# Gated cross-attention layer followed by an expert-choice mixture-of-experts feed-forward

A Trainium2 kernel in raw Bass, and a series of changes to it. Each change is traced through the code, then its result is given.

At the checked shape NQ is 8, and Q, QB and NC are 4. Attention runs as a hand-synchronised pipeline over the NQ quarters: the tensor engine turns, scores and weighs, Activation does statistics and exponentials, Pool does masks and normalisation, DVE does the residual and the routing logits, and SP moves the rows. A search of STEPS pieces then chooses CAP tokens per expert, chosen rows are gathered, and the expert loop runs split high and low matmuls, Gelu and an accumulating scatter. The buffers weights, hf, raw1 and raw2 are allocated after the early buffers are released. Semaphore waits order engines, DMAs and reused bytes; attention_over waits for all logits and all transfers out of x1 and xn2.

## The inputs

The reference program's inputs, by name, type and shape:

~~~text
x: float32 [2, 2048, 512]
ctx_1024: float32 [2, 77, 512]
mask_BxSxS2_ik0: int32 [2, 2048, 77]
g_xattn: float32 [1]
g_ffn: float32 [1]
L0_xattn_Wq: float32 [512, 512]
L0_xattn_bq: float32 [512]
L0_xattn_Wk: float32 [512, 512]
L0_xattn_bk: float32 [512]
L0_xattn_Wv: float32 [512, 512]
L0_xattn_bv: float32 [512]
L0_xattn_Wo: float32 [512, 512]
L0_xattn_bo: float32 [512]
L0_ffn_gate_w: float32 [8, 512]
L0_ffn_w1: float32 [8, 512, 2048]
L0_ffn_w2: float32 [8, 2048, 512]
~~~

## The kernel

This version passes the check below. Parts that the changes do not touch are left out, as marked.

~~~python
from contextlib import ExitStack
import numpy as np
import concourse.bass as bass
from concourse import mybir
F32 = mybir.dt.float32
F32R = mybir.dt.float32r
BF16 = mybir.dt.bfloat16
I32 = mybir.dt.int32
U32 = mybir.dt.uint32
ALU = mybir.AluOpType
ACT = mybir.ActivationFunctionType
AX = mybir.AxisListType
P = 128
BANK = 512
EPS = 1e-5
MASKED = -1.0e30
BITS = 30
BITS_PER_STEP = 3
CANDS = 2 ** BITS_PER_STEP - 1
STEPS = BITS // BITS_PER_STEP
def wait(eng, sem, value):
    if not isinstance(value, int) or value > 0:
        eng.wait_ge(sem, value)
class Tally:
    def __init__(self, sem):
        self.sem, self.n = sem, 0
    def mark(self, ins):
        ins.then_inc(self.sem, 1)
        self.n += 1
        return self.n
def flamingo_layer(nc, x, ctx_in, mask, g_xattn, g_ffn, Wq, bq, Wk, bk, Wv, bv, Wo, bo, gate_w, w1, w2, out):
    B, S, D = x.shape
    J = ctx_in.shape[1]
    E, _, F = w1.shape
    CAP = 2 * S // E
    KD = D // P
    KF = F // P
    TB = S // P
    NT = B * TB
    Q = 4
    NQ = NT // Q
    QB = NQ // B
    NC = CAP // P
    G = B * E
    BJ = B * J
    JE = J + E
    NV = 5
    SCALE = float(D) ** -0.5
# ... lines 49 to 52 left out
    xn_rows = [nc.dram_tensor(f"xn_rows{b}", [S, D], F32, kind="Internal").ap() for b in range(B)]
# ... lines 54 to 58 left out
    with whole:
        def sem(name):
            return whole.enter_context(nc.semaphore(name))
        def keep(name, shape, dt):
            return whole.enter_context(nc.sbuf_tensor(name, shape, dt))
        bank = [whole.enter_context(nc.psum_tensor(f"bank{i}", [P, BANK], F32)) for i in range(8)]
# ... lines 65 to 73 left out
        def choice(name, dt, shape=(P, TB, E)):
            return chooser.enter_context(nc.sbuf_tensor(name, list(shape), dt))
# ... lines 76 to 106 left out
        def first(name, shape, dt, stack=early):
            return stack.enter_context(nc.sbuf_tensor(name, shape, dt))
        with early:
# ... lines 110 to 128 left out
            xn2 = first("xn2", [P, 2, Q, D], F32)
            sc = first("sc", [P, 2, Q, J], F32)
            ex = first("ex", [P, 2, Q, J], F32)
            gates_raw = first("gates_raw", [P, 2], F32)
            qkc = first("qkc", [P, KD, B, JE], F32)
            cb = first("cb", [P, B, J], F32)
            vo = first("vo", [P, B, D], F32)
            vg = first("vg", [P, B, E], F32)
            mask_i = first("mask_i", [P, NT, J], I32)
            mflag = first("mflag", [P, Q, J], F32)
            mbias = first("mbias", [P, 2, Q, J], F32)
            eT = first("eT", [P, 2, Q * P], F32)
            spare = first("spare", [P, Q, D], BF16)
            xsum = first("xsum", [P, 2, Q], F32)
            xmean = first("xmean", [P, 2, Q], F32)
            xvar = first("xvar", [P, 2, Q], F32)
            st2 = first("st2", [P, Q, 6], F32)
            mv2 = first("mv2", [P, 2, Q, 2], F32)
            norm1 = first("norm1", [P, 2, 2, Q], F32)
            norm2 = first("norm2", [P, 2, 4, Q], F32)
            powers = first("powers", [P, Q], F32)
            smax = first("smax", [P, 2, Q], F32)
            smaxn = first("smaxn", [P, 2, Q], F32)
            rsum = first("rsum", [P, 2, Q], F32)
            rinv = first("rinv", [P, 2, Q], F32)
            xg1 = first("xg1", [P, 2, Q, E], F32)
            lg1 = first("lg1", [P, 2, Q, E], F32)
            vrow_i = first("vrow_i", [P, NT], I32)
            vpar_i = first("vpar_i", [P, 1], I32)
            iota_i = first("iota_i", [P, P], I32)
            x_s = first("x_s", [P, 3, Q, D], F32)
        weights = keep("weights", [P, KF, 4, D], F32R)
        W1_HIGH, W1_LOW, W2_HIGH, W2_LOW = range(4)
        hf = keep("hf", [P, 2, CAP], F32)
        hh = keep("hh", [P, 2, CAP], F32R)
        hl = keep("hl", [P, 2, CAP], F32R)
        raw1 = keep("raw1", [P, 2, KD, P], F32)
        raw2 = keep("raw2", [P, 2, D], F32)
        consts = sem("consts")
        pool_start = sem("pool_start")
# ... lines 169 to 244 left out
        BC = 3 * KD
# ... lines 246 to 251 left out
        def prep_pe(pe):
            pe.wait_ge(consts, 1)
            for n, (name, i, after) in enumerate(steps):
# ... lines 255 to 258 left out
                if n >= 2:
                    pe.wait_ge(prep_act if n % 2 == 0 else prep_dve, n // 2)
                if after is not None:
                    wait_evacuated(pe, after)
# ... lines 263 to 371 left out
                last.then_inc(mine, 1)
        turns = []
        for it in range(NQ + 1):
            turns += [("x", it, i) for i in range(Q) if it < NQ]
            turns += [("e", it - 1, 0)] if it >= 1 else []
            turns += [("s", it, 0)] if it < NQ else []
        turn_at = {t: n for n, t in enumerate(turns)}
        T_BANKS = (2, 3, 4)
        O_BANKS = (bank[0], bank[1])
        VG_BANK, SC_BANK, CHOICE_BANK = bank[5], bank[6], bank[7]
        CHOOSE_FROM, PLACES = QB + 1, 4
        def turn_bank(turn):
            return bank[T_BANKS[turn_at[turn] % 3]]
        def pe_bank_free(pe, turn):
            wait(pe, turn_out, turn_at[turn] - 2)
        def attention_pe(pe, between):
            for it in range(NQ + 1):
                q = it
                if q < NQ:
# ... lines 391 to 426 left out
                for i in range(Q):
                    q = it - 1
                    if q >= 0:
                        b = q // QB
                        if i == 0:
                            if q == 0:
                                wait_evacuated(pe, len(steps) - 1)
                            pe.wait_ge(turn_out, turn_at["e", q, 0] + 1)
                            wait(pe, logit_out, q)
                        n = Q * q + i
                        wait(pe, added, n - 1)
                        pe.matmul(O_BANKS[n % 2][:, :], eT[:, q % 2, i * P:(i + 1) * P], vo[:, b, :],
                                  start=True, stop=True).then_inc(weighed, 1)
# ... lines 440 to 444 left out
                    if i == 0 and q < NQ:
                        pe.wait_ge(turn_out, turn_at["s", q, 0] + 1)
                        wait(pe, sc_ready, q)
                        for t in range(Q):
                            last = pe.transpose(SC_BANK[:, t * JE:(t + 1) * JE], sT[:, q % 2, t * P:(t + 1) * P],
                                                ident[0:JE, 0:JE])
                        last.then_inc(scored, 1)
            for it, place in ((NQ, 2), (NQ, 3), (NQ + 1, 0), (NQ + 1, 1), (NQ + 1, 2), (NQ + 1, 3)):
                between(it, place)
        def attention_act(act):
            def sums(q):
                act.wait_ge(x_in[q % 3], 16 * (q // 3 + 1))
                wait(act, stats1, q)
                for i in range(Q):
                    last = act.activation(spare[:, i, :], x_s[:, q % 3, i, :], ACT.Copy,
                                          accum_out=xsum[:, q % 2, i:i + 1])
                last.then_inc(x_summed, 1)
                act.wait_ge(x_summed, q + 1)
                act.activation(xmean[:, q % 2, :], xsum[:, q % 2, :], ACT.Copy, scale=-1.0 / D).then_inc(mean_ready, 1)
            def squares(q):
                act.wait_ge(mean_ready, q + 1)
                wait(act, normed1, q - 1)
                for i in range(Q):
                    last = act.activation(spare[:, i, :], x_s[:, q % 3, i, :], ACT.Square,
                                          bias=xmean[:, q % 2, i:i + 1], accum_out=xvar[:, q % 2, i:i + 1])
                last.then_inc(stats1, 1)
            sums(0)
            for it in range(NQ + 1):
                q = it
                if q < NQ:
                    for i in range(Q):
                        act.wait_ge(turned, turn_at["x", q, i] + 1)
                        if q >= 2:
                            act.wait_ge(turned, turn_at["s", q - 2, 0] + 1)
                        act.activation(xT[:, q % 2, :, i * P:(i + 1) * P],
                                       turn_bank(("x", q, i))[:, :].rearrange("p (k t) -> p k t", k=KD), ACT.Copy)\
                           .then_inc(turn_out, 1)
                q = it - 1
                if q >= 0:
                    act.wait_ge(turned, turn_at["e", q, 0] + 1)
                    wait(act, routed, q - 1)
                    act.wait_ge(consts, 3)
                    act.activation(eT[0:J, q % 2, :], turn_bank(("e", q, 0))[0:J, :], ACT.Copy).then_inc(turn_out, 1)
                if it == NQ:
                    for f in range(2):
                        weight_high_act(act, 0, f)
                q = it
                if q < NQ:
                    squares(q)
                    act.wait_ge(turned, turn_at["s", q, 0] + 1)
                    wait(act, scored, q - 1)
                    act.activation(sT[:, q % 2, :], turn_bank(("s", q, 0))[0:JE, :], ACT.Copy).then_inc(turn_out, 1)
                    if q + 1 < NQ:
                        sums(q + 1)
                    act.wait_ge(smax_ready, q + 1)
                    if q >= 2:
                        act.wait_ge(turned, turn_at["e", q - 2, 0] + 1)
                        act.wait_ge(added, Q * (q - 1))
                    for i in range(Q):
                        last = act.activation(ex[:, q % 2, i, :], sc[:, q % 2, i, :], ACT.Exp,
                                              bias=smaxn[:, q % 2, i:i + 1], accum_out=rsum[:, q % 2, i:i + 1])
                    last.then_inc(exped, 1)
                if it == CHOOSE_FROM:
                    choice_act(act, 0)
        def attention_pool(pool):
            own = Tally(pool_own)
            def first_deviations(q):
                s = q % 2
                pool.wait_ge(stats1, q + 1)
                own.mark(pool.tensor_scalar(norm1[:, s, 0, :], xvar[:, s, :], 1.0 / D, EPS, ALU.mult, ALU.add))
                pool.wait_ge(pool_own, own.n)
                pool.tensor_tensor(norm1[:, s, 1, :], norm1[:, s, 0, :], powers[:, :], ALU.pow).then_inc(normed1, 1)
            def second_deviations(q):
                mv, nm, s = mv2, norm2, q % 2
                own.mark(pool.tensor_scalar(nm[:, s, 0, :], mv[:, s, :, 1], EPS, None, ALU.add))
                own.mark(pool.tensor_scalar(nm[:, s, 1, :], mv[:, s, :, 0], -1.0, None, ALU.mult))
                pool.wait_ge(pool_own, own.n)
                pool.tensor_tensor(nm[:, s, 2, :], nm[:, s, 0, :], powers[:, :], ALU.pow).then_inc(deviated2, 1)
                pool.wait_ge(deviated2, q + 1)
                own.mark(pool.tensor_tensor(nm[:, s, 3, :], nm[:, s, 1, :], nm[:, s, 2, :], ALU.mult))
                pool.wait_ge(pool_own, own.n)
            def mask_biases(q):
                if q == 0:
                    pool.wait_ge(mask_in, 16)
                    pool.wait_ge(prep_dve, 5)
                wait(pool, sc_ready, q - 1)
                wait(pool, mask_ready, q)
                own.mark(pool.tensor_scalar(mflag[:, :, :], mask_i[:, Q * q:Q * q + Q, :], 0.0, MASKED,
                                            ALU.is_equal, ALU.mult))
                pool.wait_ge(pool_own, own.n)
                pool.tensor_tensor(mbias[:, q % 2, :, :], mflag[:, :, :],
                                   cb[:, q // QB, :].unsqueeze(1).to_broadcast([P, Q, J]), ALU.add)\
                    .then_inc(mask_ready, 1)
            mask_biases(0)
            first_deviations(0)
            for it in range(NQ + 1):
                if it + 1 < NQ:
                    mask_biases(it + 1)
                if it == NQ:
                    for f in range(2):
                        weight_low_pool(pool, 0, f)
                    for c in range(NC):
                        gather_pool(pool, 0, 0, c)
                if it == 0:
                    first_deviations(1)
                q = it - 1
                if q >= 0:
                    pool.wait_ge(stats2, q + 1)
                    if q >= 2:
                        pool.wait_ge(logit_out, q - 1)
                        pool.wait_ge(xn_out[q % 2], 16 * (q // 2))
                    second_deviations(q)
                    for i in range(Q):
                        if i == Q // 2 and it + 1 < NQ:
                            first_deviations(it + 1)
                        pool.tensor_scalar(xn2[:, q % 2, i, :], x1[:, q % 2, i, :], norm2[:, q % 2, 2, i:i + 1],
                                           norm2[:, q % 2, 3, i:i + 1], ALU.mult, ALU.add).then_inc(normed2, 1)
        def attention_dve(dve, own, between):
            def step(ins):
                own.mark(ins)
                dve.wait_ge(dve_own, own.n)
            def logits_out(q):
                s = q % 2
                dve.wait_ge(routed, q + 1)
# ... lines 569 to 572 left out
                dve.tensor_tensor(logits[:, q // QB, (q % QB) * Q:(q % QB) * Q + Q, :], lg1[:, 1, :, :],
                                  norm2[:, s, 2, :].unsqueeze(2).to_broadcast([P, Q, E]), ALU.mult)\
                   .then_inc(logit_out, 1)
            def weigh(q, i):
                n = Q * q + i
                if i == 0:
                    dve.wait_ge(exped, q + 1)
                    step(dve.reciprocal(rinv[:, q % 2, :], rsum[:, q % 2, :]))
                    if q >= 2:
                        dve.wait_ge(x1_out[q % 2], 16 * (q // 2))
                        dve.wait_ge(normed2, Q * (q - 1))
                dve.wait_ge(weighed, n + 1)
                dve.scalar_tensor_tensor(out=x1[:, q % 2, i, :], in0=O_BANKS[n % 2][:, :],
                                         scalar=rinv[:, q % 2, i:i + 1], in1=x_s[:, q % 3, i, :],
                                         op0=ALU.mult, op1=ALU.add).then_inc(added, 1)
            for it in range(NQ + 1):
                for place in (0, 1):
                    between(it, place)
                if it >= 2:
                    logits_out(it - 2)
                if 0 <= it - 1 < NQ:
                    weigh(it - 1, 0)
                q = it
                if q < NQ:
                    bk = SC_BANK[:, 0:Q * JE].rearrange("p (i j) -> p i j", i=Q)
                    dve.wait_ge(scored, q + 1)
                    dve.wait_ge(normed1, q + 1)
                    dve.wait_ge(mask_ready, q + 1)
# ... lines 601 to 603 left out
                    for i in range(Q):
                        last = dve.scalar_tensor_tensor(out=sc[:, q % 2, i, :], in0=bk[:, i, 0:J],
                                                        scalar=norm1[:, q % 2, 1, i:i + 1],
                                                        in1=mbias[:, q % 2, i, :], op0=ALU.mult, op1=ALU.add)
                        own.mark(last) if i < Q - 1 else last.then_inc(sc_ready, 1)
                    dve.wait_ge(sc_ready, q + 1)
                    dve.wait_ge(dve_own, own.n)
                    step(dve.tensor_reduce(smax[:, q % 2, :], sc[:, q % 2, :, :], AX.X, ALU.max))
                    dve.tensor_scalar(smaxn[:, q % 2, :], smax[:, q % 2, :], -1.0, None, ALU.mult)\
                       .then_inc(smax_ready, 1)
                q = it - 1
                if 0 <= q < NQ:
                    for i in range(1, Q):
                        weigh(q, i)
                between(it, 2)
                if it == NQ:
                    hot_dve(dve, 0, 0, 0)
                    slots_dve(dve, 0, 0, 0)
                if 0 <= q < NQ:
                    if q >= 1:
                        dve.wait_ge(stats2, q)
                    for i in range(Q):
                        dve.wait_ge(added, Q * q + i + 1)
                        own.mark(dve.bn_stats(st2[:, i, :], x1[:, q % 2, i, :]))
                    dve.wait_ge(dve_own, own.n)
                    for i in range(Q):
                        last = dve.bn_aggr(mv2[:, q % 2, i, :], st2[:, i, :])
                        own.mark(last) if i < Q - 1 else last.then_inc(stats2, 1)
                between(it, 3)
            for c in (0, 1):
                split_tokens_dve(dve, 0, 0, c)
            logits_out(NQ - 1)
        def attention_over(eng):
            eng.wait_ge(logit_out, NQ)
            for i in range(2):
                eng.wait_ge(x1_out[i], 16 * (NQ // 2))
                eng.wait_ge(xn_out[i], 16 * (NQ // 2))
        NE = TB * E
        N_PIECES = STEPS + 3
        def flat(t):
            return t[:, :, :].rearrange("p t e -> p (t e)")
        def over_tiles(t):
            return t.unsqueeze(1).to_broadcast([P, TB, E])
        def tile_counts(dve, dst, flags):
            with nc.allow_low_precision(reason="counts up to 16"):
                return dve.tensor_reduce(dst, flags, AX.X, ALU.add)
        def choice_act(act, b):
            act.wait_ge(pdiff, b + 1)
            act.activation(flat(pexp), flat(prob), ACT.Exp).then_inc(pexped, 1)
        def choice_start_dve(dve, own, b):
            dve.wait_ge(logit_out, QB * (b + 1))
            lg = logits[:, b, :, :]
            own.mark(dve.tensor_reduce(pstat[:, 0, :], lg, AX.X, ALU.max))
            dve.wait_ge(dve_own, own.n)
            dve.tensor_tensor(prob[:, :, :], lg, pstat[:, 0, :].unsqueeze(2).to_broadcast([P, TB, E]),
                              ALU.subtract).then_inc(pdiff, 1)
        def choice_dve(dve, own, b, piece):
            def step(ins):
                own.mark(ins)
                dve.wait_ge(dve_own, own.n)
            if b == 0 and piece == 0:
                choice_start_dve(dve, own, 0)
            if piece == 0:
                own.mark(dve.memset(found[:, 0, CANDS, :], 0.0))
                dve.wait_ge(pexped, b + 1)
                step(dve.tensor_reduce(pstat[:, 1, :], pexp[:, :, :], AX.X, ALU.add))
                step(dve.reciprocal(pstat[:, 2, :], pstat[:, 1, :]))
                step(dve.tensor_tensor(prob[:, :, :], pexp[:, :, :], pstat[:, 2, :].unsqueeze(2).to_broadcast([P, TB, E]), ALU.mult))
            if 1 <= piece <= STEPS:
                s = piece - 1
                dve.wait_ge(bit_total, b * STEPS + s + 1)
                step(dve.scalar_tensor_tensor(out=found[:, s % 2, 0:CANDS, :],
                                              in0=CHOICE_BANK[:, 0:CANDS * E].rearrange("p (c e) -> p c e", c=CANDS),
                                              scalar=float(CAP), in1=cand[:, :, :].bitcast(F32),
                                              op0=ALU.is_ge, op1=ALU.mult))
                step(dve.tensor_reduce(found[:, 1 - s % 2, CANDS, :], found[:, s % 2, :, :].rearrange("p c e -> p e c"),
                                       AX.X, ALU.max))
# ... lines 681 to 716 left out
            elif piece == STEPS + 2:
# ... lines 718 to 722 left out
                dve.scalar_tensor_tensor(out=slot_hi[:, b, :, :], in0=part_i[:, :, :], scalar=1.0,
                                         in1=chosen[:, :, :], op0=ALU.add, op1=ALU.mult).then_inc(chosen_all, 1)
                dve.wait_ge(chosen_all, b + 1)
        def running_place(pe, flags):
# ... lines 727 to 730 left out
            return pe.matmul(d, below_m[:, :], f, start=False, stop=True, skip_group_check=True)
        def choice_pe(pe, b, piece):
            if piece < STEPS:
                if b == 0 and piece == 0:
                    pe.wait_ge(consts, CONSTS)
                pe.wait_ge(bit_count, b * STEPS + piece + 1)
                total = CHOICE_BANK[:, 0:CANDS * E]
                if b == 0:
# ... lines 739 to 753 left out
        def beside_attention(do):
            def between(it, place):
                at = (it - CHOOSE_FROM) * PLACES + place - 2
                if 0 <= at < N_PIECES:
                    do(0, at)
            return between
        H_BANKS = (bank[4], bank[5])
        Y_BANKS = (bank[0], bank[1], bank[2], bank[3])
        X_BANKS, SLOT_BANK = (bank[6], bank[7]), bank[7]
        LAG = 2
        AHEAD = 3
        def hidden_pe(pe, e, b, f, inside=None):
            n = e * 2 * KF + b * KF + f
            if f == 0:
                pe.wait_ge(x_split, (e * 2 + b + 1) * NC)
            if b == 0:
                pe.wait_ge(w1_low, e * KF + f + 1)
            wait(pe, h_act, n - 1)
            for k in range(KD):
                for part, xpart in ((W1_HIGH, xTh), (W1_HIGH, xTl), (W1_LOW, xTh)):
                    last = pe.matmul(H_BANKS[f % 2][:, :], weights[:, f, part, k * P:(k + 1) * P],
                                     xpart[:, b, k, :],
                                     start=(k == 0 and part == W1_HIGH and xpart is xTh),
                                     stop=(k == KD - 1 and part == W1_LOW))
                if k == 1 and inside is not None:
                    choice_pe(pe, 1, inside)
            last.then_inc(h_sum, 1)
        def output_pe(pe, e, b, f, inside=None):
            n = e * 2 * KF + b * KF + f
            pe.wait_ge(h_split, n + 1)
            if b == 0:
                pe.wait_ge(w2_low, e * KF + f + 1)
            if f == 0:
                wait(pe, y_act, (e * 2 + b) * 2)
# ... lines 788 to 796 left out
        def slots_pe(pe, g):
            pe.wait_ge(hot, g + 1)
            for t in range(TB):
                last = pe.matmul(SLOT_BANK[:, 0:NC * NV], onehot[:, t, :],
                                 carried[:, t, :, :].rearrange("p c v -> p (c v)"),
                                 start=(t == 0), stop=(t == TB - 1))
            last.then_inc(slots_sum, 1)
        def tokens_pe(pe, g, c):
            pe.wait_ge(gathered[c], (g + 1) * 16)
            wait(pe, x_split, g * NC + c - 1)
            for k in range(KD):
                last = pe.transpose(X_BANKS[c % 2][:, k * P:(k + 1) * P], xg[:, c, k * P:(k + 1) * P], ident[:, :])
            last.then_inc(x_turned, 1)
        def hot_dve(dve, g, e, b):
            wait(dve, slots_sum, g)
            lo = slot_lo[:, b, :, bass.ds(e, 1)] if not isinstance(e, int) else slot_lo[:, b, :, e:e + 1]
            hi = slot_hi[:, b, :, bass.ds(e, 1)] if not isinstance(e, int) else slot_hi[:, b, :, e:e + 1]
            va = values[:, b, :, bass.ds(e, 1), :] if not isinstance(e, int) else values[:, b, :, e:e + 1, :]
            dve.tensor_tensor(onehot[:, :, :], iota_slot[:, :].unsqueeze(1).to_broadcast([P, TB, P]),
                              lo.to_broadcast([P, TB, P]), ALU.is_equal)
            dve.tensor_tensor(blockhot[:, :, :], iota_block[:, :].unsqueeze(1).to_broadcast([P, TB, NC]),
                              hi.to_broadcast([P, TB, NC]), ALU.is_equal).then_inc(slots_own, 1)
            dve.wait_ge(slots_own, g * 4 + 1)
            dve.tensor_tensor(carried[:, :, :, :], blockhot[:, :, :].unsqueeze(3).to_broadcast([P, TB, NC, NV]),
                              va.to_broadcast([P, TB, NC, NV]), ALU.mult).then_inc(hot, 1)
        def slots_dve(dve, g, e, b):
            dve.wait_ge(slots_sum, g + 1)
            dve.tensor_copy(got[:, :, :], SLOT_BANK[:, 0:NC * NV].rearrange("p (c v) -> p c v", c=NC))\
               .then_inc(slots_own, 1)
            dve.wait_ge(slots_own, g * 4 + 2)
            dve.tensor_tensor(slot_gate[:, b, 0, :], got[:, :, 3], got[:, :, 4], ALU.add).then_inc(slots_own, 1)
            dve.wait_ge(slots_own, g * 4 + 3)
            dve.tensor_tensor(slot_gate[:, b, 1, :], got[:, :, 2], slot_gate[:, b, 0, :], ALU.add)\
               .then_inc(slots_own, 1)
            for c in range(NC):
                wait(dve, scattered[c], (g - 1) * 16)
            row = dve.scalar_tensor_tensor(out=slot_row[:, b, :], in0=got[:, :, 0], scalar=float(P),
                                           in1=got[:, :, 1], op0=ALU.mult, op1=ALU.add)
            if b == 0:
                row.then_inc(slots_ready, 1)
            else:
                row.then_inc(row_ready, 1)
                dve.wait_ge(row_ready, e + 1)
                dve.tensor_scalar(slot_source[:, :], slot_row[:, b, :], float(-b * S), None, ALU.add)\
                   .then_inc(slots_ready, 1)
        def split_tokens_dve(dve, g, b, c):
            dve.wait_ge(x_turned, g * NC + c + 1)
            src = X_BANKS[c % 2][:, :].rearrange("p (k t) -> p k t", k=KD)
            high, low = xTh[:, b, :, c * P:(c + 1) * P], xTl[:, b, :, c * P:(c + 1) * P]
            dve.tensor_copy(high, src).then_inc(x_high, 1)
            dve.wait_ge(x_high, g * NC + c + 1)
            dve.tensor_tensor(low, src, high.bitcast(F32), ALU.subtract).then_inc(x_split, 1)
        def split_hidden_dve(dve, e, b, f):
            n = e * 2 * KF + b * KF + f
# ... lines 851 to 856 left out
        def gelu_act(act, e, b, f):
            n = e * 2 * KF + b * KF + f
            act.wait_ge(h_sum, n + 1)
            wait(act, h_split, n - 1)
            act.activation(hf[:, f % 2, :], H_BANKS[f % 2][:, :], ACT.Gelu).then_inc(h_act, 1)
        def output_rows(eng, e, b, c, done):
            g = e * 2 + b
            eng.wait_ge(y_sum, e * 2 * KF + (b + 1) * KF)
            wait(eng, scattered[c], g * 16)
            gate = slot_gate[:, b, 1, c:c + 1]
# ... lines 867 to 870 left out
            ins.then_inc(done, 1)
        def weight_high_act(act, e, f):
            n = e * KF + f
            used = (e - 1) * 2 * KF + KF + f + 1
            wait(act, h_sum, used)
            wait(act, y_sum, used)
            act.wait_ge(w1_in[f % 2], e * (KF // 2) * 16 + (f // 2 + 1) * 16)
            act.activation(weights[:, f, W1_HIGH, :], raw1[:, f % 2, :, :].rearrange("p k f -> p (k f)"), ACT.Copy).then_inc(w1_high, 1)
            act.wait_ge(w2_in[f % 2], e * (KF // 2) * 16 + (f // 2 + 1) * 16)
            act.activation(weights[:, f, W2_HIGH, :], raw2[:, f % 2, :], ACT.Copy).then_inc(w2_high, 1)
        def weight_low_pool(pool, e, f):
            n = e * KF + f
            pool.wait_ge(w1_high, n + 1)
            pool.tensor_tensor(weights[:, f, W1_LOW, :], raw1[:, f % 2, :, :].rearrange("p k f -> p (k f)"),
                               weights[:, f, W1_HIGH, :].bitcast(F32), ALU.subtract)\
                .then_inc(w1_low, 1)
            pool.wait_ge(w2_high, n + 1)
            pool.tensor_tensor(weights[:, f, W2_LOW, :], raw2[:, f % 2, :], weights[:, f, W2_HIGH, :].bitcast(F32),
                               ALU.subtract)\
                .then_inc(w2_low, 1)
        def gather_pool(pool, g, b, c):
            pool.wait_ge(slots_ready, g + 1)
            wait(pool, x_turned, (g - 1) * NC + c + 1)
            if isinstance(g, int) and g == 0:
                for i in range(2):
                    pool.wait_ge(xn_out[i], 16 * (QB // 2))
            pool.sem_inc(gathers, 1)
            source = slot_row[:, 0, c:c + 1] if b == 0 else slot_source[:, c:c + 1]
            pool.indirect_dma_start(xg[:, c, :], None, xn_rows[b],
                                    bass.IndirectOffsetOnAxis(ap=source, axis=0))\
                .then_inc(gathered[c], 16)
        def scatter_pool(pool, e, b, c):
            g = e * 2 + b
            done, at = (y_act, c) if c < 2 else (y_dve, c - 2)
            pool.wait_ge(done, g * 2 + at + 1)
            for other in range(NC):
                wait(pool, scattered[other], g * 16)
            pool.sem_inc(scatters, 1)
            pool.indirect_dma_start(out_rows, bass.IndirectOffsetOnAxis(ap=slot_row[:, b, c:c + 1], axis=0),
                                    y[:, c, :], None, compute_op=ALU.add).then_inc(scattered[c], 16)
        USUAL = (1, 3, (4, 6, 8, 10), (6, 8, 10, 12))
        FIRST = (11, 12, (12, 12, 12, 12), (14, 14, 15, 15))
        def next_group(e, b):
            return (e, 1) if b == 0 else (e + 1, 0)
        def plan(e, b):
            return FIRST if isinstance(e, int) and e == 0 and b == 0 else USUAL
        def choice_pieces(e, b, f):
            if isinstance(e, int) and e == 0 and b == 0 and f >= 0:
                pairs = N_PIECES - 1 - FIRST[0]
                first = 1 + f + min(f, pairs)
                return [n for n in range(first, first + (2 if f < pairs else 1)) if n < N_PIECES]
            return []
        def choice_places(e, b, f):
            last, this = choice_pieces(e, b, f - 1) + [None, None], choice_pieces(e, b, f) + [None]
            return 0 if f == 0 and this[0] == 1 else last[1], this[0]
        def new_weights(e, b, f, final):
            if isinstance(e, int) and e == 0 and b == 0:
                return [(0, f + AHEAD)] if f + AHEAD < KF else []
            if b == 0 and f < LAG and not (isinstance(e, int) and e == 0):
                return [(e, KF - LAG + f)]
            if b == 1 and f >= LAG and not final:
                return [(e + 1, f - LAG)]
            return []
        def expert_pe(pe, e, final):
            for b in range(B):
                end = final and b == B - 1
                ne, nb = next_group(e, b)
                g = e * 2 + b + 1
                hot_at, slots_at, gather_at, turn_at_f = plan(e, b)
                for f in range(KF):
                    late, soon = choice_places(e, b, f)
                    if f + 1 < KF:
                        hidden_pe(pe, e, b, f + 1, late)
                    if not end and f == slots_at:
                        slots_pe(pe, g)
                    for c in range(NC):
                        if not end and turn_at_f[c] == f:
                            tokens_pe(pe, g, c)
                    if f + 1 == KF and not end:
                        hidden_pe(pe, ne, nb, 0)
                    output_pe(pe, e, b, f, soon)
# ... lines 952 to 976 left out
        def expert_act(act, e, final):
            for b in range(B):
                end = final and b == B - 1
                ne, nb = next_group(e, b)
                for f in range(KF):
                    if f + 1 < KF:
                        gelu_act(act, e, b, f + 1)
                    elif not end:
                        gelu_act(act, ne, nb, 0)
                    for chunk in new_weights(e, b, f, final):
                        weight_high_act(act, *chunk)
                for c in (0, 1):
                    output_rows(act, e, b, c, y_act)
        def expert_pool(pool, e, final):
            for b in range(B):
                end = final and b == B - 1
                ne, nb = next_group(e, b)
                g = e * 2 + b + 1
                hot_at, slots_at, gather_at, turn_at_f = plan(e, b)
                for f in range(KF):
                    for chunk in new_weights(e, b, f, final):
                        weight_low_pool(pool, *chunk)
                    for c in range(NC):
                        if not end and gather_at[c] == f:
                            gather_pool(pool, g, nb, c)
                for c in range(NC):
                    scatter_pool(pool, e, b, c)
        def load_weights(sp, e, f):
            n = e * KF + f
            wait(sp, w1_low, n - 1)
            sp.dma_start(raw1[:, f % 2, :, :], w1_v[e, :, :, f * P:(f + 1) * P] if isinstance(e, int) else
                         w1_v[bass.ds(e, 1), :, :, f * P:(f + 1) * P].rearrange("o p k f -> (o p) k f"))\
              .then_inc(w1_in[f % 2], 16)
            wait(sp, w2_low, n - 1)
            sp.dma_start(raw2[:, f % 2, :], w2_v[e, :, f, :] if isinstance(e, int) else
                         w2_v[bass.ds(e, 1), :, f, :].rearrange("o p d -> (o p) d"))\
              .then_inc(w2_in[f % 2], 16)
        CONSTS = 5 + CANDS
        @block.sync
        def _(sp):
            small = [(bias_rows[0:KD, :], bk.rearrange("(c p) -> c p", p=P)),
# ... lines 1018 to 1020 left out
                     (gate_raw[:, :], gate_w)]
            sp.dma_start(raw_k[:, :, :], Wk.rearrange("(c p) e -> p c e", p=P)).then_inc(lin[2], 16)
            for dst, src in small:
                sp.dma_start(dst, src).then_inc(lin[0], 16)
            sp.dma_start(ctx_raw[:, :, :], ctx_in.rearrange("b j d -> j b d")).then_inc(lin[1], 16)
            sp.dma_start(x_s[:, 0, :, :], x_q[0]).then_inc(x_in[0], 16)
            sp.dma_start(raw_q[:, :, :], Wq.rearrange("(c p) e -> p c e", p=P)).then_inc(lin[3], 16)
            sp.dma_start(raw_v[:, :, :], Wv.rearrange("(c p) e -> p c e", p=P)).then_inc(lin[4], 16)
            sp.dma_start(x_s[:, 1, :, :], x_q[1]).then_inc(x_in[1], 16)
            sp.dma_start(raw_o[:, :, :], Wo.rearrange("(c p) e -> p c e", p=P)).then_inc(lin[5], 16)
            sp.dma_start(mask_i[:, :, :], mask_v).then_inc(mask_in, 16)
            sp.dma_start(x_s[:, 2, :, :], x_q[2]).then_inc(x_in[2], 16)
            for q in range(NQ):
                sp.wait_ge(added, Q * q + Q)
                sp.dma_start(out_q[q], x1[:, q % 2, :, :]).then_inc(x1_out[q % 2], 16)
                if q + 3 < NQ:
                    sp.dma_start(x_s[:, q % 3, :, :], x_q[q + 3]).then_inc(x_in[q % 3], 16)
                elif q + 3 < NQ + 2:
                    load_weights(sp, 0, q + 3 - NQ)
                elif q + 1 == NQ:
                    for f in (2, 3):
                        load_weights(sp, 0, f)
                sp.wait_ge(normed2, Q * q + Q)
                sp.dma_start(xn_q[q // QB][q % QB], xn2[:, q % 2, :, :]).then_inc(xn_out[q % 2], 16)
            for f in range(4, KF):
                load_weights(sp, 0, f)
            with sp.Fori(1, E) as e:
                for f in range(KF):
                    load_weights(sp, e, f)
            for c in range(NC):
                sp.wait_ge(scattered[c], 16 * G)
        @block.gpsimd
        def _(pool):
            pool.dma_start(gates_raw[:, 0:1], g_xattn.rearrange("(a o) -> a o", o=1).to_broadcast([P, 1]))\
# ... lines 1055 to 1069 left out
            for c in range(CANDS):
                pool.memset(bit_table[:, 0, c, :], (c + 1) << (BITS - BITS_PER_STEP)).then_inc(consts, 1)
            pool.wait_ge(pool_start, 5)
            pool.affine_select(out=below_m[:, :], in_=below_m[:, :], compare_op=ALU.is_gt, fill=0.0, base=0,
                               pattern=[[1, P]], channel_multiplier=-1).then_inc(consts, 1)
            pool.iota(vrow_i[:, :], pattern=[[1, NT]], base=0, channel_multiplier=0).then_inc(iotas, 1)
            pool.iota(vpar_i[:, :], pattern=[[1, 1]], base=0, channel_multiplier=1).then_inc(iotas, 1)
            pool.iota(iota_i[:, :], pattern=[[1, P]], base=0, channel_multiplier=0).then_inc(iotas, 1)
            attention_pool(pool)
            weight_low_pool(pool, 0, 2)
            attention_over(pool)
            expert_pool(pool, 0, False)
            with pool.Fori(1, E - 1) as e:
                expert_pool(pool, e, False)
            expert_pool(pool, E - 1, True)
        @block.scalar
        def _(act):
            act.wait_ge(lin[6], 32)
            act.activation(gates[:, :], gates_raw[:, :], ACT.Tanh).then_inc(gates_done, 1)
            prep_out(act, prep_act, True)
            attention_act(act)
            act.wait_ge(scored, NQ)
            weight_high_act(act, 0, 2)
            choice_act(act, 1)
            act.activation(spare_gate[:, :], gates[:, 0:1], ACT.Gelu)
            act.wait_ge(added, Q * NQ)
            gelu_act(act, 0, 0, 0)
            attention_over(act)
            expert_act(act, 0, False)
            with act.Fori(1, E - 1) as e:
                expert_act(act, e, False)
            expert_act(act, E - 1, True)
        @block.vector
        def _(dve):
            own = Tally(dve_own)
            prep_out(dve, prep_dve, False)
            dve.wait_ge(iotas, 3)
# ... lines 1107 to 1109 left out
                own.mark(dve.tensor_copy(values[:, b, :, :, 1],
                                         vpar_i[:, 0:1].unsqueeze(2).to_broadcast([P, TB, E])))
            own.mark(dve.tensor_copy(iota_slot[:, :], iota_i[:, :]))
            own.mark(dve.tensor_scalar(iota_block[:, :], iota_i[:, 0:NC], 1.0, None, ALU.add))
            dve.wait_ge(consts, CONSTS)
            for s in range(1, STEPS):
                own.mark(dve.tensor_scalar(bit_table[:, s, :, :], bit_table[:, 0, :, :], BITS_PER_STEP * s, None,
                                           ALU.logical_shift_right))
            attention_dve(dve, own, beside_attention(lambda b, n: choice_dve(dve, own, b, n)))
            choice_start_dve(dve, own, 1)
            for c in (2, 3):
                split_tokens_dve(dve, 0, 0, c)
            choice_dve(dve, own, 1, 0)
            split_hidden_dve(dve, 0, 0, 0)
            expert_dve(dve, own, 0, False)
            with dve.Fori(1, E - 1) as e:
                expert_dve(dve, None, e, False)
            expert_dve(dve, None, E - 1, True)
        @block.tensor
        def _(pe):
            prep_pe(pe)
            attention_pe(pe, beside_attention(lambda b, n: choice_pe(pe, b, n)))
            slots_pe(pe, 0)
            for c in range(NC):
                tokens_pe(pe, 0, c)
            hidden_pe(pe, 0, 0, 0)
            pe.wait_ge(logit_out, NQ)
            expert_pe(pe, 0, False)
            with pe.Fori(1, E - 1) as e:
                expert_pe(pe, e, False)
            expert_pe(pe, E - 1, True)
INPUTS = ["x", "ctx_1024", "mask_BxSxS2_ik0", "g_xattn", "g_ffn", "L0_xattn_Wq", "L0_xattn_bq", "L0_xattn_Wk",
          "L0_xattn_bk", "L0_xattn_Wv", "L0_xattn_bv", "L0_xattn_Wo", "L0_xattn_bo", "L0_ffn_gate_w", "L0_ffn_w1",
          "L0_ffn_w2"]
def kernel(**inputs):
    import concourse.bacc as bacc
    from concourse.bass_utils import run_bass_kernel_spmd
    nc = bacc.Bacc("TRN2", target_bir_lowering=False, num_devices=1)
    arrays, args = {}, []
    for name in INPUTS:
        a = np.ascontiguousarray(inputs[name])
        arrays[f"in_{name}"] = a
        args.append(nc.dram_tensor(f"in_{name}", a.shape, mybir.dt.from_np(a.dtype), kind="ExternalInput").ap())
    shape = inputs["x"].shape
    args.append(nc.dram_tensor("layer_out", shape, F32, kind="ExternalOutput").ap())
# ... lines 1155 to 1158 left out
~~~

## The check

Each version is built for the chip and then run in the instruction-level simulator with its race detector on. The run must end, and the outputs must be finite and agree with the reference within bounds. A version can fail by a data race (a PSUM bank conflict among them), a semaphore race, a deadlock, NaN or inf, wrong values, a read of memory that it has not written, or a refusal by the build. The simulator fills memory that was never written with NaN and refuses most reads of bytes that still belong to an earlier tile.

## Change 1, to the kernel above

This one passes the check and is taken as given; some later changes start from it.

~~~diff
--- before.py
+++ after.py
@@ -135,6 +135,7 @@
             vo = first("vo", [P, B, D], F32)
             vg = first("vg", [P, B, E], F32)
             mask_i = first("mask_i", [P, NT, J], I32)
+            x_s = first("x_s", [P, 3, Q, D], F32)
             mflag = first("mflag", [P, Q, J], F32)
             mbias = first("mbias", [P, 2, Q, J], F32)
             eT = first("eT", [P, 2, Q * P], F32)
@@ -156,7 +157,6 @@
             vrow_i = first("vrow_i", [P, NT], I32)
             vpar_i = first("vpar_i", [P, 1], I32)
             iota_i = first("iota_i", [P, P], I32)
-            x_s = first("x_s", [P, 3, Q, D], F32)
         weights = keep("weights", [P, KF, 4, D], F32R)
         W1_HIGH, W1_LOW, W2_HIGH, W2_LOW = range(4)
         hf = keep("hf", [P, 2, CAP], F32)
@@ -585,7 +585,7 @@
                 dve.scalar_tensor_tensor(out=x1[:, q % 2, i, :], in0=O_BANKS[n % 2][:, :],
                                          scalar=rinv[:, q % 2, i:i + 1], in1=x_s[:, q % 3, i, :],
                                          op0=ALU.mult, op1=ALU.add).then_inc(added, 1)
-            for it in range(NQ + 1):
+            for it in range(NQ + 2):
                 for place in (0, 1):
                     between(it, place)
                 if it >= 2:
@@ -630,9 +630,6 @@
                         last = dve.bn_aggr(mv2[:, q % 2, i, :], st2[:, i, :])
                         own.mark(last) if i < Q - 1 else last.then_inc(stats2, 1)
                 between(it, 3)
-            for c in (0, 1):
-                split_tokens_dve(dve, 0, 0, c)
-            logits_out(NQ - 1)
         def attention_over(eng):
             eng.wait_ge(logit_out, NQ)
             for i in range(2):
@@ -650,25 +647,21 @@
         def choice_act(act, b):
             act.wait_ge(pdiff, b + 1)
             act.activation(flat(pexp), flat(prob), ACT.Exp).then_inc(pexped, 1)
-        def choice_start_dve(dve, own, b):
-            dve.wait_ge(logit_out, QB * (b + 1))
-            lg = logits[:, b, :, :]
-            own.mark(dve.tensor_reduce(pstat[:, 0, :], lg, AX.X, ALU.max))
-            dve.wait_ge(dve_own, own.n)
-            dve.tensor_tensor(prob[:, :, :], lg, pstat[:, 0, :].unsqueeze(2).to_broadcast([P, TB, E]),
-                              ALU.subtract).then_inc(pdiff, 1)
         def choice_dve(dve, own, b, piece):
             def step(ins):
                 own.mark(ins)
                 dve.wait_ge(dve_own, own.n)
-            if b == 0 and piece == 0:
-                choice_start_dve(dve, own, 0)
+            over_e = [pstat[:, i, :].unsqueeze(2).to_broadcast([P, TB, E]) for i in range(3)]
             if piece == 0:
+                dve.wait_ge(logit_out, QB * (b + 1))
+                lg = logits[:, b, :, :]
+                step(dve.tensor_reduce(pstat[:, 0, :], lg, AX.X, ALU.max))
+                dve.tensor_tensor(prob[:, :, :], lg, over_e[0], ALU.subtract).then_inc(pdiff, 1)
                 own.mark(dve.memset(found[:, 0, CANDS, :], 0.0))
                 dve.wait_ge(pexped, b + 1)
                 step(dve.tensor_reduce(pstat[:, 1, :], pexp[:, :, :], AX.X, ALU.add))
                 step(dve.reciprocal(pstat[:, 2, :], pstat[:, 1, :]))
-                step(dve.tensor_tensor(prob[:, :, :], pexp[:, :, :], pstat[:, 2, :].unsqueeze(2).to_broadcast([P, TB, E]), ALU.mult))
+                step(dve.tensor_tensor(prob[:, :, :], pexp[:, :, :], over_e[2], ALU.mult))
             if 1 <= piece <= STEPS:
                 s = piece - 1
                 dve.wait_ge(bit_total, b * STEPS + s + 1)
@@ -909,7 +902,7 @@
             pool.indirect_dma_start(out_rows, bass.IndirectOffsetOnAxis(ap=slot_row[:, b, c:c + 1], axis=0),
                                     y[:, c, :], None, compute_op=ALU.add).then_inc(scattered[c], 16)
         USUAL = (1, 3, (4, 6, 8, 10), (6, 8, 10, 12))
-        FIRST = (11, 12, (12, 12, 12, 12), (14, 14, 15, 15))
+        FIRST = (10, 11, (11, 11, 12, 12), (13, 14, 14, 15))
         def next_group(e, b):
             return (e, 1) if b == 0 else (e + 1, 0)
         def plan(e, b):
@@ -920,9 +913,6 @@
                 first = 1 + f + min(f, pairs)
                 return [n for n in range(first, first + (2 if f < pairs else 1)) if n < N_PIECES]
             return []
-        def choice_places(e, b, f):
-            last, this = choice_pieces(e, b, f - 1) + [None, None], choice_pieces(e, b, f) + [None]
-            return 0 if f == 0 and this[0] == 1 else last[1], this[0]
         def new_weights(e, b, f, final):
             if isinstance(e, int) and e == 0 and b == 0:
                 return [(0, f + AHEAD)] if f + AHEAD < KF else []
@@ -938,7 +928,7 @@
                 g = e * 2 + b + 1
                 hot_at, slots_at, gather_at, turn_at_f = plan(e, b)
                 for f in range(KF):
-                    late, soon = choice_places(e, b, f)
+                    late, soon = (choice_pieces(e, b, f - 1) + [None, None])[1], (choice_pieces(e, b, f) + [None])[0]
                     if f + 1 < KF:
                         hidden_pe(pe, e, b, f + 1, late)
                     if not end and f == slots_at:
@@ -1037,12 +1027,9 @@
                     sp.dma_start(x_s[:, q % 3, :, :], x_q[q + 3]).then_inc(x_in[q % 3], 16)
                 elif q + 3 < NQ + 2:
                     load_weights(sp, 0, q + 3 - NQ)
-                elif q + 1 == NQ:
-                    for f in (2, 3):
-                        load_weights(sp, 0, f)
                 sp.wait_ge(normed2, Q * q + Q)
                 sp.dma_start(xn_q[q // QB][q % QB], xn2[:, q % 2, :, :]).then_inc(xn_out[q % 2], 16)
-            for f in range(4, KF):
+            for f in range(2, KF):
                 load_weights(sp, 0, f)
             with sp.Fori(1, E) as e:
                 for f in range(KF):
@@ -1116,10 +1103,10 @@
                 own.mark(dve.tensor_scalar(bit_table[:, s, :, :], bit_table[:, 0, :, :], BITS_PER_STEP * s, None,
                                            ALU.logical_shift_right))
             attention_dve(dve, own, beside_attention(lambda b, n: choice_dve(dve, own, b, n)))
-            choice_start_dve(dve, own, 1)
-            for c in (2, 3):
+            choice_dve(dve, own, 1, 0)
+            for c in range(NC):
                 split_tokens_dve(dve, 0, 0, c)
-            choice_dve(dve, own, 1, 0)
+            attention_over(dve)
             split_hidden_dve(dve, 0, 0, 0)
             expert_dve(dve, own, 0, False)
             with dve.Fori(1, E - 1) as e:
@@ -1132,8 +1119,8 @@
             slots_pe(pe, 0)
             for c in range(NC):
                 tokens_pe(pe, 0, c)
-            hidden_pe(pe, 0, 0, 0)
             pe.wait_ge(logit_out, NQ)
+            hidden_pe(pe, 0, 0, 0, 0)
             expert_pe(pe, 0, False)
             with pe.Fori(1, E - 1) as e:
                 expert_pe(pe, e, False)
~~~

## Change 2, to the kernel above

~~~diff
--- before.py
+++ after.py
@@ -135,6 +135,7 @@
             vo = first("vo", [P, B, D], F32)
             vg = first("vg", [P, B, E], F32)
             mask_i = first("mask_i", [P, NT, J], I32)
+            x_s = first("x_s", [P, 3, Q, D], F32)
             mflag = first("mflag", [P, Q, J], F32)
             mbias = first("mbias", [P, 2, Q, J], F32)
             eT = first("eT", [P, 2, Q * P], F32)
@@ -156,7 +157,6 @@
             vrow_i = first("vrow_i", [P, NT], I32)
             vpar_i = first("vpar_i", [P, 1], I32)
             iota_i = first("iota_i", [P, P], I32)
-            x_s = first("x_s", [P, 3, Q, D], F32)
         weights = keep("weights", [P, KF, 4, D], F32R)
         W1_HIGH, W1_LOW, W2_HIGH, W2_LOW = range(4)
         hf = keep("hf", [P, 2, CAP], F32)
@@ -585,7 +585,7 @@
                 dve.scalar_tensor_tensor(out=x1[:, q % 2, i, :], in0=O_BANKS[n % 2][:, :],
                                          scalar=rinv[:, q % 2, i:i + 1], in1=x_s[:, q % 3, i, :],
                                          op0=ALU.mult, op1=ALU.add).then_inc(added, 1)
-            for it in range(NQ + 1):
+            for it in range(NQ + 2):
                 for place in (0, 1):
                     between(it, place)
                 if it >= 2:
@@ -661,14 +661,17 @@
             def step(ins):
                 own.mark(ins)
                 dve.wait_ge(dve_own, own.n)
-            if b == 0 and piece == 0:
-                choice_start_dve(dve, own, 0)
+            over_e = [pstat[:, i, :].unsqueeze(2).to_broadcast([P, TB, E]) for i in range(3)]
             if piece == 0:
+                dve.wait_ge(logit_out, QB * (b + 1))
+                lg = logits[:, b, :, :]
+                step(dve.tensor_reduce(pstat[:, 0, :], lg, AX.X, ALU.max))
+                dve.tensor_tensor(prob[:, :, :], lg, over_e[0], ALU.subtract).then_inc(pdiff, 1)
                 own.mark(dve.memset(found[:, 0, CANDS, :], 0.0))
                 dve.wait_ge(pexped, b + 1)
                 step(dve.tensor_reduce(pstat[:, 1, :], pexp[:, :, :], AX.X, ALU.add))
                 step(dve.reciprocal(pstat[:, 2, :], pstat[:, 1, :]))
-                step(dve.tensor_tensor(prob[:, :, :], pexp[:, :, :], pstat[:, 2, :].unsqueeze(2).to_broadcast([P, TB, E]), ALU.mult))
+                step(dve.tensor_tensor(prob[:, :, :], pexp[:, :, :], over_e[2], ALU.mult))
             if 1 <= piece <= STEPS:
                 s = piece - 1
                 dve.wait_ge(bit_total, b * STEPS + s + 1)
@@ -909,7 +912,7 @@
             pool.indirect_dma_start(out_rows, bass.IndirectOffsetOnAxis(ap=slot_row[:, b, c:c + 1], axis=0),
                                     y[:, c, :], None, compute_op=ALU.add).then_inc(scattered[c], 16)
         USUAL = (1, 3, (4, 6, 8, 10), (6, 8, 10, 12))
-        FIRST = (11, 12, (12, 12, 12, 12), (14, 14, 15, 15))
+        FIRST = (10, 11, (11, 11, 12, 12), (13, 14, 14, 15))
         def next_group(e, b):
             return (e, 1) if b == 0 else (e + 1, 0)
         def plan(e, b):
@@ -1037,12 +1040,9 @@
                     sp.dma_start(x_s[:, q % 3, :, :], x_q[q + 3]).then_inc(x_in[q % 3], 16)
                 elif q + 3 < NQ + 2:
                     load_weights(sp, 0, q + 3 - NQ)
-                elif q + 1 == NQ:
-                    for f in (2, 3):
-                        load_weights(sp, 0, f)
                 sp.wait_ge(normed2, Q * q + Q)
                 sp.dma_start(xn_q[q // QB][q % QB], xn2[:, q % 2, :, :]).then_inc(xn_out[q % 2], 16)
-            for f in range(4, KF):
+            for f in range(2, KF):
                 load_weights(sp, 0, f)
             with sp.Fori(1, E) as e:
                 for f in range(KF):
@@ -1076,8 +1076,9 @@
             pool.iota(vpar_i[:, :], pattern=[[1, 1]], base=0, channel_multiplier=1).then_inc(iotas, 1)
             pool.iota(iota_i[:, :], pattern=[[1, P]], base=0, channel_multiplier=0).then_inc(iotas, 1)
             attention_pool(pool)
-            weight_low_pool(pool, 0, 2)
             attention_over(pool)
+            for f in range(2, AHEAD):
+                weight_low_pool(pool, 0, f)
             expert_pool(pool, 0, False)
             with pool.Fori(1, E - 1) as e:
                 expert_pool(pool, e, False)
@@ -1088,13 +1089,12 @@
             act.activation(gates[:, :], gates_raw[:, :], ACT.Tanh).then_inc(gates_done, 1)
             prep_out(act, prep_act, True)
             attention_act(act)
-            act.wait_ge(scored, NQ)
-            weight_high_act(act, 0, 2)
             choice_act(act, 1)
             act.activation(spare_gate[:, :], gates[:, 0:1], ACT.Gelu)
-            act.wait_ge(added, Q * NQ)
+            attention_over(act)
+            for f in range(2, AHEAD):
+                weight_high_act(act, 0, f)
             gelu_act(act, 0, 0, 0)
-            attention_over(act)
             expert_act(act, 0, False)
             with act.Fori(1, E - 1) as e:
                 expert_act(act, e, False)
~~~

The change moves x_s, extends the attention_dve loop by one pass, puts the first choice steps into choice_dve, and places chunk 2's weights and the first gelu_act after attention_over. Two things are to be checked: whether logit_out reaches NQ only after DVE's last logits_out access, and whether pdiff counts one write of prob per batch, so that no write meets choice_act's read.

With NQ = 8, `for it in range(NQ + 2):` reaches `logits_out(it - 2)` at it = 2 to 9, so q = 0 to 7 each give one `.then_inc(logit_out, 1)`. The tail of attention_dve still stands: after two split_tokens_dve calls comes `logits_out(NQ - 1)`, a second write of `logits[:, 1, 12:16, :]` and a ninth increment. Next on DVE is `choice_start_dve(dve, own, 1)`, whose `dve.wait_ge(logit_out, QB * (b + 1))` asks for 8. The loop's call has already met it, so nothing orders the second write before the tensor_reduce over `logits[:, 1, :, :]`. The Trainium skill's VectorE page says the drain between two DVE operations does not make a read after a write safe. This read races.

For pdiff, choice_dve gives one increment for b = 0; for b = 1 both choice_start_dve and choice_dve write prob, making three. choice_act(act, 1) passes at 2, so its Exp is unordered with the third write. That second fault lies later in DVE's queue, so the race on logits is met first.

Verdict: it fails with a data race.

Result: the version failed with a data race.

~~~text
RaceCondition: Single-core race (core 0)
READ(logits) without proper synchronization with prior op WRITE(logits) which is DVE instruction #297, but this READ is only synchronized with DVE instructions through #296.
Prior Instruction I-2878 : DVE TensorTensor wait:S[deviated2]>=8 out=[dt.float32@logits_set+224:[[256, 128], [1, 32]]] in=[dt.float32@lg1_set+32:[[64, 128], [1, 32]], dt.float32@norm2_set+24:[[32, 128], [1, 4], [0, 8]]] op=AluOpType.mult  update:S[logit_out]++1
Current Instruction I-2880 : DVE TensorReduce wait:S[logit_out]>=8 out=[dt.float32@pstat_set:[[48, 128], [1, 16]]] in=[dt.float32@logits_set+128:[[256, 128], [8, 16], [1, 8]]] op=AluOpType.max axis=AxisListType.X  update:S[dve_own]++1
~~~

## Change 3, on top of change 1

This one passes the check and is taken as given; a later change starts from it.

~~~diff
--- before.py
+++ after.py
@@ -135,7 +135,6 @@
             vo = first("vo", [P, B, D], F32)
             vg = first("vg", [P, B, E], F32)
             mask_i = first("mask_i", [P, NT, J], I32)
-            x_s = first("x_s", [P, 3, Q, D], F32)
             mflag = first("mflag", [P, Q, J], F32)
             mbias = first("mbias", [P, 2, Q, J], F32)
             eT = first("eT", [P, 2, Q * P], F32)
@@ -157,6 +156,7 @@
             vrow_i = first("vrow_i", [P, NT], I32)
             vpar_i = first("vpar_i", [P, 1], I32)
             iota_i = first("iota_i", [P, P], I32)
+            x_s = first("x_s", [P, 3, Q, D], F32)
         weights = keep("weights", [P, KF, 4, D], F32R)
         W1_HIGH, W1_LOW, W2_HIGH, W2_LOW = range(4)
         hf = keep("hf", [P, 2, CAP], F32)
@@ -378,7 +378,7 @@
         turn_at = {t: n for n, t in enumerate(turns)}
         T_BANKS = (2, 3, 4)
         O_BANKS = (bank[0], bank[1])
-        VG_BANK, SC_BANK, CHOICE_BANK = bank[5], bank[6], bank[7]
+        SC_BANK, VG_BANK, CHOICE_BANK = bank[5], bank[6], bank[7]
         CHOOSE_FROM, PLACES = QB + 1, 4
         def turn_bank(turn):
             return bank[T_BANKS[turn_at[turn] % 3]]
@@ -543,8 +543,6 @@
                 if it == NQ:
                     for f in range(2):
                         weight_low_pool(pool, 0, f)
-                    for c in range(NC):
-                        gather_pool(pool, 0, 0, c)
                 if it == 0:
                     first_deviations(1)
                 q = it - 1
@@ -616,9 +614,6 @@
                     for i in range(1, Q):
                         weigh(q, i)
                 between(it, 2)
-                if it == NQ:
-                    hot_dve(dve, 0, 0, 0)
-                    slots_dve(dve, 0, 0, 0)
                 if 0 <= q < NQ:
                     if q >= 1:
                         dve.wait_ge(stats2, q)
@@ -1063,8 +1058,11 @@
             pool.iota(vpar_i[:, :], pattern=[[1, 1]], base=0, channel_multiplier=1).then_inc(iotas, 1)
             pool.iota(iota_i[:, :], pattern=[[1, P]], base=0, channel_multiplier=0).then_inc(iotas, 1)
             attention_pool(pool)
-            weight_low_pool(pool, 0, 2)
+            for c in range(NC):
+                gather_pool(pool, 0, 0, c)
             attention_over(pool)
+            for f in range(2, AHEAD):
+                weight_low_pool(pool, 0, f)
             expert_pool(pool, 0, False)
             with pool.Fori(1, E - 1) as e:
                 expert_pool(pool, e, False)
@@ -1075,13 +1073,12 @@
             act.activation(gates[:, :], gates_raw[:, :], ACT.Tanh).then_inc(gates_done, 1)
             prep_out(act, prep_act, True)
             attention_act(act)
-            act.wait_ge(scored, NQ)
-            weight_high_act(act, 0, 2)
             choice_act(act, 1)
             act.activation(spare_gate[:, :], gates[:, 0:1], ACT.Gelu)
-            act.wait_ge(added, Q * NQ)
+            attention_over(act)
+            for f in range(2, AHEAD):
+                weight_high_act(act, 0, f)
             gelu_act(act, 0, 0, 0)
-            attention_over(act)
             expert_act(act, 0, False)
             with act.Fori(1, E - 1) as e:
                 expert_act(act, e, False)
@@ -1103,6 +1100,8 @@
                 own.mark(dve.tensor_scalar(bit_table[:, s, :, :], bit_table[:, 0, :, :], BITS_PER_STEP * s, None,
                                            ALU.logical_shift_right))
             attention_dve(dve, own, beside_attention(lambda b, n: choice_dve(dve, own, b, n)))
+            hot_dve(dve, 0, 0, 0)
+            slots_dve(dve, 0, 0, 0)
             choice_dve(dve, own, 1, 0)
             for c in range(NC):
                 split_tokens_dve(dve, 0, 0, c)
@@ -1119,7 +1118,6 @@
             slots_pe(pe, 0)
             for c in range(NC):
                 tokens_pe(pe, 0, c)
-            pe.wait_ge(logit_out, NQ)
             hidden_pe(pe, 0, 0, 0, 0)
             expert_pe(pe, 0, False)
             with pe.Fori(1, E - 1) as e:
~~~

## Change 4, on top of change 1

~~~diff
--- before.py
+++ after.py
@@ -1063,8 +1063,9 @@
             pool.iota(vpar_i[:, :], pattern=[[1, 1]], base=0, channel_multiplier=1).then_inc(iotas, 1)
             pool.iota(iota_i[:, :], pattern=[[1, P]], base=0, channel_multiplier=0).then_inc(iotas, 1)
             attention_pool(pool)
-            weight_low_pool(pool, 0, 2)
             attention_over(pool)
+            for f in range(2, AHEAD):
+                weight_low_pool(pool, 0, f)
             expert_pool(pool, 0, False)
             with pool.Fori(1, E - 1) as e:
                 expert_pool(pool, e, False)
@@ -1075,13 +1076,12 @@
             act.activation(gates[:, :], gates_raw[:, :], ACT.Tanh).then_inc(gates_done, 1)
             prep_out(act, prep_act, True)
             attention_act(act)
-            act.wait_ge(scored, NQ)
-            weight_high_act(act, 0, 2)
             choice_act(act, 1)
             act.activation(spare_gate[:, :], gates[:, 0:1], ACT.Gelu)
-            act.wait_ge(added, Q * NQ)
+            attention_over(act)
+            for f in range(2, AHEAD):
+                weight_high_act(act, 0, f)
             gelu_act(act, 0, 0, 0)
-            attention_over(act)
             expert_act(act, 0, False)
             with act.Fori(1, E - 1) as e:
                 expert_act(act, e, False)
@@ -1119,7 +1119,6 @@
             slots_pe(pe, 0)
             for c in range(NC):
                 tokens_pe(pe, 0, c)
-            pe.wait_ge(logit_out, NQ)
             hidden_pe(pe, 0, 0, 0, 0)
             expert_pe(pe, 0, False)
             with pe.Fori(1, E - 1) as e:
~~~

The change moves chunk 2's weight work and the first gelu_act behind attention_over on Activation and Pool, and drops the tensor engine's wait on logit_out before hidden_pe. Two things are to be checked: whether the remaining waits order logits_out's last read of VG_BANK before hidden_pe writes bank[5], and whether attention_over can complete on both engines without the chunk 2 work now placed after it.

VG_BANK is bank[5], which hidden_pe writes as `H_BANKS[f % 2]` at f = 1. The f = 0 call runs `pe.wait_ge(x_split, (e * 2 + b + 1) * NC)`, a count of 4. Those increments come from four split_tokens_dve calls, which DVE runs after choice_dve(dve, own, 1, 0). That call opens with `dve.wait_ge(logit_out, QB * (b + 1))`, a count of 8, and the eighth increment closes logits_out(7) in pass it = 9. The last bank[5] read, logit_out 8, x_split 4 and the matmuls form one chain, so the dropped wait was already implied.

attention_over needs logit_out 8 and 64 on each x1_out and xn_out. SP's quarter loop loads only chunks 0 and 1; their `wait(sp, w1_low, n - 1)` values are -1 and 0, which are skipped. Its remaining waits, added and normed2, are fed by attention_dve and attention_pool, ahead of attention_over. Four transfers of 16 per parity give 64. Chunk 2's load follows that loop and needs w1_low 1, from chunk 0 inside attention_pool. Both engines pass and then make chunk 2; x1_out at 64 each follows added 32 and so scored 8, so the two waits dropped on Activation are implied.

Verdict: it passes the check.

Result: the version passed the check.

## Change 5, on top of change 3

~~~diff
--- before.py
+++ after.py
@@ -135,6 +135,7 @@
             vo = first("vo", [P, B, D], F32)
             vg = first("vg", [P, B, E], F32)
             mask_i = first("mask_i", [P, NT, J], I32)
+            x_s = first("x_s", [P, 3, Q, D], F32)
             mflag = first("mflag", [P, Q, J], F32)
             mbias = first("mbias", [P, 2, Q, J], F32)
             eT = first("eT", [P, 2, Q * P], F32)
@@ -156,7 +157,6 @@
             vrow_i = first("vrow_i", [P, NT], I32)
             vpar_i = first("vpar_i", [P, 1], I32)
             iota_i = first("iota_i", [P, P], I32)
-            x_s = first("x_s", [P, 3, Q, D], F32)
         weights = keep("weights", [P, KF, 4, D], F32R)
         W1_HIGH, W1_LOW, W2_HIGH, W2_LOW = range(4)
         hf = keep("hf", [P, 2, CAP], F32)
@@ -378,7 +378,7 @@
         turn_at = {t: n for n, t in enumerate(turns)}
         T_BANKS = (2, 3, 4)
         O_BANKS = (bank[0], bank[1])
-        SC_BANK, VG_BANK, CHOICE_BANK = bank[5], bank[6], bank[7]
+        VG_BANK, SC_BANK, CHOICE_BANK = bank[5], bank[6], bank[7]
         CHOOSE_FROM, PLACES = QB + 1, 4
         def turn_bank(turn):
             return bank[T_BANKS[turn_at[turn] % 3]]
@@ -543,6 +543,8 @@
                 if it == NQ:
                     for f in range(2):
                         weight_low_pool(pool, 0, f)
+                    for c in range(NC):
+                        gather_pool(pool, 0, 0, c)
                 if it == 0:
                     first_deviations(1)
                 q = it - 1
~~~

The change moves x_s ahead of mflag again, restores the earlier SC_BANK and VG_BANK, and issues the first four gather_pool calls as well inside attention_pool at it == NQ. Two things are to be checked: whether writes to hf, raw1 and raw2 follow the last access to the early bytes beneath them, and whether slots_ready can reach 1 without anything Pool issues after that gather_pool wait.

gelu_act(act, 0, 0, 0) stands after attention_over(act), so hf is first written after logit_out 8 and every x1_out and xn_out transfer. The first raw1 and raw2 loads are issued at q = 5 and 6, behind added 24 and 28, and wait on nothing Pool's gathers supply. What decides is the second place.

In attention_pool at it == NQ, gather_pool(pool, 0, 0, 0) runs `pool.wait_ge(slots_ready, g + 1)`, a count of 1. Behind it in Pool's order is second_deviations(7), which writes `nm[:, s, 2, :]` and gives deviated2 its eighth increment. slots_dve gives slots_ready, but it follows attention_dve, whose pass it = 9 runs logits_out(7). That call multiplies by `norm2[:, s, 2, :]`, so DVE must wait for deviated2 8 and is held at 7. hot_dve then never gives hot 1, slots_pe never gives slots_sum 1, and slots_ready stays 0: the circle is closed.

A second fault follows: the gather loop after attention_pool remains and would rewrite xg with no wait on tokens_pe, since `(g - 1) * NC + c + 1` is at most 0. Pool never gets that far.

Verdict: it deadlocks.

Result: the version deadlocked.

~~~text
DeadlockException: Deadlock detected!
simulate(): machine quiescent with 55 timeline(s) still parked — deadlock:
  core 0 I-106: parked on SemWait { wait: SyncWait { sync_type: semaphore, id: 126, ant_name: Some("normed2"), wait_mode: sem_ge_imm, wait_value: Some(32), wait_reg: None }, receive_overhead_ns: 0 }
  core 0 I-1613: parked on SemWait { wait: SyncWait { sync_type: semaphore, id: 142, ant_name: Some("pdiff"), wait_mode: sem_ge_imm, wait_value: Some(2), wait_reg: None }, receive_overhead_ns: 8 }
  core 0 I-1614: parked on DeviceAcquire { device: Engine { engine: Activation, component: WAIT_STAGE }, role: OTHER, parts: DeviceParts { mask: 65535, mode: 0 } }
  core 0 I-1618: parked on DeviceAcquire { device: Engine { engine: Activation, component: WAIT_STAGE }, role: OTHER, parts: DeviceParts { mask: 65535, mode: 0 } }
[cut]
~~~

## Change 6, to the kernel above

~~~diff
--- before.py
+++ after.py
@@ -1076,8 +1076,9 @@
             pool.iota(vpar_i[:, :], pattern=[[1, 1]], base=0, channel_multiplier=1).then_inc(iotas, 1)
             pool.iota(iota_i[:, :], pattern=[[1, P]], base=0, channel_multiplier=0).then_inc(iotas, 1)
             attention_pool(pool)
-            weight_low_pool(pool, 0, 2)
             attention_over(pool)
+            for f in range(2, AHEAD):
+                weight_low_pool(pool, 0, f)
             expert_pool(pool, 0, False)
             with pool.Fori(1, E - 1) as e:
                 expert_pool(pool, e, False)
@@ -1088,13 +1089,12 @@
             act.activation(gates[:, :], gates_raw[:, :], ACT.Tanh).then_inc(gates_done, 1)
             prep_out(act, prep_act, True)
             attention_act(act)
-            act.wait_ge(scored, NQ)
-            weight_high_act(act, 0, 2)
             choice_act(act, 1)
             act.activation(spare_gate[:, :], gates[:, 0:1], ACT.Gelu)
-            act.wait_ge(added, Q * NQ)
+            attention_over(act)
+            for f in range(2, AHEAD):
+                weight_high_act(act, 0, f)
             gelu_act(act, 0, 0, 0)
-            attention_over(act)
             expert_act(act, 0, False)
             with act.Fori(1, E - 1) as e:
                 expert_act(act, e, False)
~~~

The change moves weight chunk 2's high and low parts after attention_over on Activation and Pool, and replaces Activation's waits on scored and added with attention_over before the first gelu_act. Two things are to be checked: whether load_weights and the xn_out transfers can proceed without chunk 2's w1_low and w2_low, and whether gelu_act's first write to hf follows the last access to the early bytes beneath it.

At q = 7 SP waits for added 32 and runs load_weights for chunks 2 and 3, whose `wait(sp, w1_low, n - 1)` and w2_low waits ask for 1 and 2. Those counts come from weight_low_pool(pool, 0, f) for f = 0 and 1 at it == NQ, fed by weight_high_act in attention_act; both stand ahead of attention_over. SP then waits for normed2 32 and issues the last xn_q transfer. The first load to ask for chunk 2's count of 3 is load_weights(sp, 0, 4), after the loop. Each xn_out therefore reaches 4 × 16 = 64 without chunk 2.

attention_over(act) now precedes gelu_act(act, 0, 0, 0), the first write to hf. logit_out 8 closes DVE's use of lg1 and norm2 and, through routed 8, the tensor engine's reads of eT. x1_out at 64 each follows added 32, which follows scored 8 through sc_ready, smax_ready and exped, so both dropped waits are implied and x_s, sc, ex and vo are finished. xn_out at 64 each follows normed2 32, so Pool's norm2 reads and the transfers out of xn2 are finished. hf and chunk 2 of weights are written only after these.

Verdict: it passes the check.

Result: the version passed the check.
